# A change to a kernel

A Trainium2 kernel in raw Bass. Each change is traced through the code before it is run; then its result is given, and at the end why.

## The inputs

From the reference program:

~~~python
kernel_name = 'mk_sandwich_d1_jaxref_r8_2ba04a'
_drawn_inputs = setup_inputs
def setup_inputs(seed: int=0):
    np.random.seed(seed)
    _w = jnp.asarray
    def _L0_attn_setup():
        import jax, jax.numpy as jnp
        import numpy as np
        DIM = 512
        N_HEADS = 32
        N_KV_HEADS = 8
        HEAD_DIM = DIM // N_HEADS
        N_REP = N_HEADS // N_KV_HEADS
        THETA = 10000.0
        B, S = (4, 128)
        def _rope_cos_sin(seq_len):
            freqs = 1.0 / THETA ** (jnp.arange(0, HEAD_DIM, 2, dtype=jnp.float32) / HEAD_DIM)
            t = jnp.arange(seq_len, dtype=jnp.float32)
            ang = jnp.outer(t, freqs)
            return (jnp.cos(ang), jnp.sin(ang))
        def _apply_rope(x, cos, sin):
            xr = x[..., 0::2]
            xi = x[..., 1::2]
            c = cos[None, :, None, :]
            s = sin[None, :, None, :]
            out_r = xr * c - xi * s
            out_i = xr * s + xi * c
            return jnp.stack([out_r, out_i], axis=-1).reshape(x.shape)
        key = jax.random.key(seed)
        ks = jax.random.split(key, 5)
        sc = 1.0 / np.sqrt(DIM).astype(np.float32)
        x = jax.random.normal(ks[0], (B, S, DIM), jnp.float32)
        wq = jax.random.normal(ks[1], (DIM, N_HEADS * HEAD_DIM), jnp.float32) * sc
        wk = jax.random.normal(ks[2], (DIM, N_KV_HEADS * HEAD_DIM), jnp.float32) * sc
        wv = jax.random.normal(ks[3], (DIM, N_KV_HEADS * HEAD_DIM), jnp.float32) * sc
        wo = jax.random.normal(ks[4], (N_HEADS * HEAD_DIM, DIM), jnp.float32) * sc
        return {'x': x, 'wq': wq, 'wk': wk, 'wv': wv, 'wo': wo}
    _L0_attn_in = _L0_attn_setup()
    def _L0_ffn_setup():
        import jax, jax.numpy as jnp
        import numpy as np
        BATCH, TOK, DIM, OUT = (4, 256, 512, 512)
        E, R, TOP_K = (8, 16, 2)
        SCALING = 16.0 / R
        key = jax.random.key(seed)
        ks = jax.random.split(key, 6)
        return {'x': jax.random.normal(ks[0], (BATCH, TOK, DIM), dtype=jnp.float32), 'W_base': jax.random.normal(ks[1], (OUT, DIM), dtype=jnp.float32) / np.sqrt(DIM), 'b_base': jax.random.normal(ks[2], (OUT,), dtype=jnp.float32) * 0.01, 'W_gate': jax.random.normal(ks[3], (E, DIM), dtype=jnp.float32) * 0.01, 'A': jax.random.normal(ks[4], (E, R, DIM), dtype=jnp.float32) / np.sqrt(DIM), 'B': jax.random.normal(ks[5], (OUT, OUT // OUT * R * 0 + R), dtype=jnp.float32)[None].repeat(E, 0) * 0.0 + jax.random.normal(ks[5], (E, OUT, R), dtype=jnp.float32) * 0.02}
    _L0_ffn_in = _L0_ffn_setup()
    _d = {'L0_attn_x': _L0_attn_in['x'], 'L0_attn_wq': _L0_attn_in['wq'], 'L0_attn_wk': _L0_attn_in['wk'], 'L0_attn_wv': _L0_attn_in['wv'], 'L0_attn_wo': _L0_attn_in['wo'], 'L0_ffn_W_base': _L0_ffn_in['W_base'], 'L0_ffn_b_base': _L0_ffn_in['b_base'], 'L0_ffn_W_gate': _L0_ffn_in['W_gate'], 'L0_ffn_A': _L0_ffn_in['A'], 'L0_ffn_B': _L0_ffn_in['B']}
    _x0 = _d['L0_attn_x']
    _d['L0_attn_x'] = jax.random.normal(jax.random.fold_in(jax.random.key(seed), 1), (4, 256, 512), dtype=_x0.dtype)
    del _x0
    return _d
def setup_inputs(seed=0):
    import zlib
    import numpy as np
    out = dict(_drawn_inputs(seed))
    spreads = {}
    factors = {'L0_ffn_b_base': 8.0}
    for name, (base, spread) in spreads.items():
        noise = np.random.default_rng([zlib.crc32(name.encode()), seed]).standard_normal(out[name].shape)
        drawn = base * np.exp(spread * noise) if base else spread * noise
        out[name] = jnp.asarray(drawn.astype(out[name].dtype))
    for name, factor in factors.items():
        out[name] = (out[name] * factor).astype(out[name].dtype)
    return out
~~~

## The kernel

This version passes the check below. Parts that the changes do not touch are left out, as marked.

~~~python
from contextlib import ExitStack
import numpy as np
import concourse.bass as bass
from concourse import mybir
F32 = mybir.dt.float32
F32R = mybir.dt.float32r
BF16 = mybir.dt.bfloat16
U32 = mybir.dt.uint32
ALU = mybir.AluOpType
ACT = mybir.ActivationFunctionType
AX = mybir.AxisListType
P = 128
BATCH, SEQ, DIM = 4, 256, 512
HEADS, KV_HEADS, HEAD_DIM = 32, 8, 16
REP = HEADS // KV_HEADS
FREQS = HEAD_DIM // 2
EXPERTS, RANK = 8, 16
EPS = 1e-5
TOKENS = BATCH * SEQ
TILES = TOKENS // P
KC = DIM // P
HALF = TOKENS // 2
GROUP_KV = 4
GROUP_HEADS = GROUP_KV * REP
GROUPS = BATCH * KV_HEADS // GROUP_KV
UNITS = BATCH * KV_HEADS
PARTS = 3
MAX_PARTS = 2
RUNS = ((0, 3), (3, 2), (5, 1))
TERMS = 6
SROWS = TERMS * HEAD_DIM
TROWS = SROWS + MAX_PARTS
RING = 4
PRING = 8
ST_LAG = 9
MAX_LAG = 6
PV_LAG = 14
STEPS = 4 * (GROUPS - 1) + PV_LAG + 3
VECTOR_OUT = 5
EARLY = {UNITS + ST_LAG - 1: 0, STEPS - 2: 1}
EARLY_OUT = {UNITS + 1: 0, UNITS + ST_LAG - 1: 1}
# ... lines 42 to 44 left out
SPLIT_WEIGHTS = {15 + j: j for j in range(8)}
CAT = DIM + EXPERTS * RANK + EXPERTS
CATH = CAT // 2
YB = DIM - CATH
MASKED = -(2.0 ** 127)
def build(nc, x, wq, wk, wv, wo, wcat, lora_b, bias, tables, ident, maskq, iota, out):
    ctx = ExitStack()
    with ctx:
        place = {}
        def sb(name, shape, dt=F32):
            place[name] = nc.sbuf_base
            return ctx.enter_context(nc.sbuf_tensor(name, shape, dt))
        def over(name, shape, region, column):
            return nc.alloc_sbuf_tensor_at(name, shape, F32R, offset=place[region] + 4 * column)
        def sem(name):
            return ctx.enter_context(nc.semaphore(name))
# ... lines 61 to 123 left out
        ps = ctx.enter_context(nc.psum_tensor("ps", [P, 8, 512], F32))
        q_scr = nc.dram_tensor("q_scr", [2, SROWS, GROUP_HEADS, TOKENS], BF16, kind="Internal").ap()
        k_scr = nc.dram_tensor("k_scr", [2, SROWS, KV_HEADS, HALF], BF16, kind="Internal").ap()
        o_scr = nc.dram_tensor("o_scr", [GROUPS, P, REP * SEQ], F32, kind="Internal").ap()
        r_scr = nc.dram_tensor("r_scr", [GROUPS, 64, 64], F32, kind="Internal").ap()
# ... lines 129 to 206 left out
        SETS = [(0, 0), "K", (0, 1), (1, 0), (1, 1)]
        SET_BANKS = [(2, 3), (4, 5), (6, 7), (2, 3), (4, 5)]
        set_of = {s: i for i, s in enumerate(SETS)}
        WRITES_Q = WRITES_K = 16 * 2 * len(RUNS)
        quarters = [(w[:, j, :], h[:, j, :], l[:, j, :]) for w, h, l in ((wo_sb, wo_h, wo_l), (wcat_sb, wcat_h, wcat_l))
                    for j in range(4)]
        def wait_o(engine, count):
            late = count - 2 * VECTOR_OUT
            engine.wait_ge(o_ready[late > 0], late if late > 0 else count)
        def copy_o(engine, copy, gi, qt):
            engine.wait_ge(o_psum, 2 * gi + qt + 1)
            if gi >= 2 and qt == 0:
                engine.wait_ge(o_stored[gi % 2], 16 * (gi // 2))
            copy(o_sb[:, gi % 2, :, qt * P:(qt + 1) * P], ps[:, 6 + qt, :].rearrange("p (r n) -> p r n", r=REP))\
                .then_inc(o_ready[gi >= VECTOR_OUT], 1)
        block = ctx.enter_context(nc.Block())
        @block.sync
        def _(sp):
# ... lines 225 to 241 left out
            def write_q(i):
                half, g = SETS[i]
                dst = q_scr[g].rearrange("(s i f) h n -> i (f h) s n", s=TERMS, i=2)
                for ri in range(2):
                    if i == 4:
                        sp.wait_ge(late_low, ri + 1)
                    else:
                        sp.wait_ge(part_l[ri], i + 1)
                    sp.wait_ge(part_m, 2 * i + 1 + ri)
                    for first, count in RUNS:
                        sp.dma_start(dst[ri, :, first:first + count, half * HALF:(half + 1) * HALF],
                                     parts[:, i % 2, ri, 0:count, :]).then_inc(scr_written[i], 16)
# ... lines 254 to 264 left out
                    rows = parts[half * 64:half * 64 + 64, i % 2, ri, part:part + 1, :]
                    sp.dma_start(dst[ri, :, first:first + count, :], rows.broadcast_to([64, count, HALF]))\
                        .then_inc(k_written[half], 16)
            def wait_ring(gi):
                if gi >= RING:
                    sp.wait_ge(t_psum, 2 * GROUP_KV * (gi - RING + 1))
                elif gi >= 2:
                    sp.wait_ge(xnt_psum, TILES)
            def load_q(gi):
                b, g = divmod(gi, 2)
                sp.wait_ge(scr_written[set_of[b // 2, g]], WRITES_Q)
                wait_ring(gi)
                sp.dma_start(qst[0:SROWS, gi % RING, :, :], q_scr[g, :, :, b * SEQ:(b + 1) * SEQ])\
                    .then_inc(qk_loaded[gi % RING], 16)
            def load_k(gi):
                b, g = divmod(gi, 2)
                sp.wait_ge(k_written[b // 2], WRITES_K)
                wait_ring(gi)
                sp.dma_start(kst[0:SROWS, gi % RING, :, :],
                             k_scr[b // 2, :, g * GROUP_KV:(g + 1) * GROUP_KV, (b % 2) * SEQ:(b % 2 + 1) * SEQ])\
                    .then_inc(qk_loaded[gi % RING], 16)
            def stack_max(gi):
                sp.wait_ge(mrow_ready, gi + 1)
                for part in range(MAX_PARTS):
                    sp.dma_start(qst[SROWS + part:SROWS + part + 1, gi % RING, :, :],
                                 mrow[part * GROUP_HEADS:(part + 1) * GROUP_HEADS, gi % 2, :])\
                        .then_inc(mrow_stacked[gi % 2], 16)
            def send_out(gi):
                wait_o(sp, 2 * gi + 2)
                sp.dma_start(o_scr[gi], o_sb[:, gi % 2, :, :].rearrange("p r n -> p (r n)"))\
                    .then_inc(o_stored[gi % 2], 16)
            def fetch_out(gi):
                b, g = divmod(gi, 2)
                rows = slice(64 * g, 64 * g + 64)
                src = o_scr[gi].rearrange("(j e) n -> j e n", j=GROUP_KV)
                sp.wait_ge(o_stored[gi % 2], 16 * (gi // 2 + 1))
                if gi >= 2:
                    sp.wait_ge(rden_ready, gi - 1)
                sp.dma_start(den_pk[rows, :], src[:, HEAD_DIM, :].rearrange("j (c n) -> j c n", n=64))\
                    .then_inc(den_loaded[gi % 4], 16)
                sp.dma_start(attn_t[rows, b, :], src[:, 0:HEAD_DIM, :]).then_inc(num_loaded[gi % 4], 16)
            def store_rden(gi):
                sp.wait_ge(rden_ready, gi + 1)
                sp.dma_start(r_scr[gi], rden_pk[64 * (gi % 2):64 * (gi % 2) + 64, :]).then_inc(rden_stored[gi % 2], 16)
            def spread_rden(gi):
                b, g = divmod(gi, 2)
                sp.wait_ge(rden_stored[g], 16 * (b + 1))
                if b >= 1:
                    sp.wait_ge(attn_ready, b)
                src = r_scr[gi].rearrange("(j c) n -> j (c n)", j=GROUP_KV)
                sp.dma_start(rden_bc[64 * g:64 * g + 64, :],
                             src.unsqueeze(1).broadcast_to([GROUP_KV, HEAD_DIM, REP * SEQ])).then_inc(rden_loaded[gi % 4], 16)
            write_q(0)
            load_q(0)
            load_q(2)
            for part in range(PARTS):
                for half in range(2):
                    write_k(part, half)
            load_k(0)
            load_k(1)
            write_q(2)
            load_q(1)
            load_k(2)
            load_k(3)
            load_q(3)
            write_q(3)
            for n in range(MAX_LAG, STEPS + 5):
                for lag, count, what in ((MAX_LAG, GROUPS, stack_max), (PV_LAG + 3, GROUPS, send_out),
                                         (PV_LAG + 4, GROUPS, fetch_out), (PV_LAG + 6, GROUPS, store_rden),
                                         (PV_LAG + 7, GROUPS, spread_rden)):
                    gi, r = divmod(n - lag, 4)
                    if r == 0 and 0 <= gi < count:
                        what(gi)
                if n == WRITE_4:
                    write_q(4)
                gi, r = divmod(n - ST_LAG - 4, 4)
                if r == 0 and 0 <= gi < GROUPS - RING:
                    load_k(gi + RING)
                    load_q(gi + RING)
            for t in range(TILES):
                if t < TILES - 1:
                    sp.wait_ge(out_ready, t + 1)
                else:
                    sp.wait_ge(last_ready, 1)
                sp.dma_start(out[t * P:(t + 1) * P, :], out_sb[:, t % 2, :]).then_inc(out_stored[t % 2], 16)
            for i in range(2):
                sp.wait_ge(out_stored[i], 16 * TILES // 2)
        @block.gpsimd
        def _(pool):
            pool.memset(eps_sb[:, :], EPS).then_inc(pool_const, 1)
            pool.memset(v_aug[:, :, :, :], 0.0).then_inc(pool_const, 1)
            pool.wait_ge(pool_const, 2)
            pool.memset(v_aug[:, :, :, HEAD_DIM:HEAD_DIM + 1], 1.0).then_inc(pool_const, 1)
            pool.wait_ge(pool_const, 3)
            pool.memset(kst[SROWS:TROWS, :, :, :], 1.0).then_inc(pool_const, 1)
            pool.wait_ge(pool_const, 4)
            for i in range(len(SETS) - 1):
                a = i % 2
                pool.wait_ge(rope_mul, i + 1)
                if i >= 2:
                    pool.wait_ge(part_l[1], i - 1)
                    pool.wait_ge(part_h, 2 * (i - 2) + 2)
                pool.tensor_tensor(rot[:, a, 1, :], rope_t[:, a, 2, :], rope_t[:, a, 3, :], ALU.add).then_inc(rot_i, 1)
                pool.wait_ge(rot_i, i + 1)
                pool.wait_ge(part_h, 2 * i + 2)
                pool.tensor_tensor(resid[:, a, 1, :], rot[:, a, 1, :], parts[:, a, 1, 0, :], ALU.subtract)\
                    .then_inc(resid1[1], 1)
                pool.wait_ge(resid1[1], i + 1)
                pool.wait_ge(part_m, 2 * i + 2)
                pool.tensor_tensor(parts[:, a, 1, 2, :], resid[:, a, 1, :], parts[:, a, 1, 1, :], ALU.subtract)\
                    .then_inc(part_l[1], 1)
            def rotate_late():
                cos, sin = (tab_sb[:, j, :].unsqueeze(1).broadcast_to([P, 2, SEQ]) for j in range(2))
                re, im = (late_set[:, i, :].rearrange("p (b n) -> p b n", b=2) for i in range(2))
                pool.wait_ge(late_copied, 2)
                for j, (val, table) in enumerate(((re, cos), (im, sin), (re, sin), (im, cos))):
                    pool.tensor_tensor(late_mul[:, j, :].rearrange("p (b n) -> p b n", b=2), val, table, ALU.mult)\
                        .then_inc(late_multiplied, 1)
                for i, op in enumerate((ALU.subtract, ALU.add)):
                    pool.wait_ge(late_multiplied, 2 * i + 2)
                    pool.tensor_tensor(late_rot[:, i, :], late_mul[:, 2 * i, :], late_mul[:, 2 * i + 1, :], op)\
                        .then_inc(late_rotated, 1)
            def leave_late():
                for i in range(2):
                    pool.wait_ge(late_rotated, i + 1)
                    pool.wait_ge(part_h, 2 * 4 + 1 + i)
                    pool.tensor_tensor(late_resid[i], late_rot[:, i, :], parts[:, 0, i, 0, :], ALU.subtract)\
                        .then_inc(late_left, 1)
            def low_late():
                for i in range(2):
                    pool.wait_ge(late_left, i + 1)
                    pool.wait_ge(part_m, 2 * 4 + 1 + i)
                    pool.tensor_tensor(parts[:, 0, i, 2, :], late_resid[i], parts[:, 0, i, 1, :], ALU.subtract)\
                        .then_inc(late_low, 1)
            def divide(b):
                for g in range(2):
                    pool.wait_ge(num_loaded[(2 * b + g) % 4], 16 * (b // 2 + 1))
                    pool.wait_ge(rden_loaded[(2 * b + g) % 4], 16 * (b // 2 + 1))
                pool.tensor_tensor(attn_t[:, b, :], attn_t[:, b, :], rden_bc[:, :], ALU.mult).then_inc(attn_ready, 1)
            def attn_low_part(b):
                pool.wait_ge(attn_high, b + 1)
                pool.tensor_tensor(attn_l[:, b, :], attn_t[:, b, :], attn_h[:, b % 2, :].bitcast(F32), ALU.subtract)\
                    .then_inc(attn_low, 1)
            def residuals(s):
                t5 = s - 5
                if 0 <= t5 < TILES - 1:
                    pool.wait_ge(z2_ready, t5 + 1)
                    if t5 >= 2:
                        pool.wait_ge(out_stored[t5 % 2], 16 * (t5 // 2))
                    pool.tensor_tensor(out_sb[:, t5 % 2, :], x_sb[:, t5, :], z2[:, t5 % 2, :], ALU.add)\
                        .then_inc(out_ready, 1)
                if s < TILES:
                    pool.wait_ge(z1_ready, s + 1)
                    pool.tensor_tensor(x_sb[:, s, :], x_sb[:, s, :], z1[:, s % 2, :], ALU.add).then_inc(x1_ready, 1)
            for n in range(STEPS):
                u = n - ST_LAG
                if 0 <= u < UNITS:
                    pool.wait_ge(exp_done, 2 * u + 2)
                    blocks = probs[:, u % PRING, 0:3:2, :].rearrange("p a (r q) -> p a r q", r=REP)
                    pool.affine_select(out=blocks, in_=blocks, compare_op=ALU.is_ge, fill=0.0, base=0,
                                       pattern=[[0, 2], [0, REP], [1, P]], channel_multiplier=-1)\
                        .then_inc(probs_masked, 1)
                if n == ROTATE_4:
                    rotate_late()
                if n == SPLIT_HIGH_4:
                    leave_late()
                if n == SPLIT_MIDDLE_4:
                    low_late()
                if n in EARLY:
                    residuals(EARLY[n])
                b, r = divmod(n - PV_LAG - 12, 8)
                if r == 0 and 0 <= b < BATCH - 1:
                    divide(b)
                if r == 2 and 0 <= b < BATCH - 2:
                    attn_low_part(b)
                if n in SPLIT_WEIGHTS:
                    j = SPLIT_WEIGHTS[n]
                    pool.wait_ge(weight_high, j + 1)
                    whole, high, low = quarters[j]
                    pool.tensor_tensor(low, whole, high.bitcast(F32), ALU.subtract).then_inc(weight_low, 1)
            for s in range(2, TILES + 5):
                residuals(s)
                if s == 3:
                    divide(BATCH - 1)
                if s in (2, 4):
                    attn_low_part(BATCH - 3 + s // 2)
        @block.scalar
        def _(act):
            act.wait_ge(pool_const, 1)
            def bring_table(k, t):
                nc.scalar.activation(unused[:, k, t:t + 1], eps_sb[:, 0:1], (ACT.Exp, ACT.Sqrt)[k])
            bring_table(1, TILES)
            def sqrt(k, t):
                act.wait_ge(var_ready[k], t + 1)
                nc.scalar.activation(std[:, k, t:t + 1], mv[:, k, t, 1:2], ACT.Sqrt, bias=eps_sb[:, 0:1])\
                    .then_inc(std_ready[k], 1)
            def copy_xnt(t):
                act.wait_ge(xnt_psum, t + 1)
                nc.scalar.copy(xn_t[:, :, t * P:(t + 1) * P], ps[:, t % 2, :].rearrange("p (c n) -> p c n", c=KC))\
                    .then_inc(xnt_ready, 1)
            def split_high(i):
                a = i % 2
                for ri, ready in enumerate((rot_r, rot_i)):
                    if i == 4:
                        act.wait_ge(late_rotated, ri + 1)
                    else:
                        act.wait_ge(ready, i + 1)
                    if i >= 2:
                        if SETS[i - 2] == "K":
                            act.wait_ge(k_written[0], WRITES_K)
                            act.wait_ge(k_written[1], WRITES_K)
                        else:
                            act.wait_ge(scr_written[i - 2], WRITES_Q)
                    nc.scalar.copy(parts[:, a, ri, 0, :], (late_rot if i == 4 else rot[:, a])[:, ri, :])\
                        .then_inc(part_h, 1)
            def split_middle(i):
                a = i % 2
                for ri in range(2):
                    if i == 4:
                        act.wait_ge(late_left, ri + 1)
                    else:
                        act.wait_ge(resid1[ri], i + 1)
                    nc.scalar.copy(parts[:, a, ri, 1, :], late_resid[ri] if i == 4 else resid[:, a, ri, :])\
                        .then_inc(part_m, 1)
            def copy_v(g):
                act.wait_ge(v_psum, g + 1)
                act.wait_ge(pool_const, 3)
                for i in range(4):
                    last = nc.scalar.copy(v_aug[:, 4 * g + i, :, 0:HEAD_DIM],
                                          ps[:, 6 + g, i * P:(i + 1) * P].rearrange("p (h d) -> p h d", d=HEAD_DIM))
                last.then_inc(v_ready, 1)
            sqrt(0, 0)
            for t in range(1, 4):
                sqrt(0, t)
                copy_xnt(t - 1)
            sqrt(0, 4)
            copy_xnt(3)
# ... lines 502 to 512 left out
            def normalise(k, t, dst, src, ready):
                nc.scalar.activation(dst, src, ACT.Identity, scale=rstd[:, k, t:t + 1],
                                     bias=nmr[:, k, t:t + 1]).then_inc(ready, 1)
            def attn_high_part(b):
                act.wait_ge(attn_ready, b + 1)
                if b == 0:
                    act.wait_ge(late_rotated, 2)
                if b >= 2:
                    act.wait_ge(wo_psum, 2 * (b - 2) + 2)
                    act.wait_ge(attn_high, b)
                nc.scalar.copy(attn_h[:, b % 2, :], attn_t[:, b, :]).then_inc(attn_high, 1)
            def high_of_transpose(t):
                act.wait_ge(xn1t_psum, t + 1)
                if t >= 2:
                    act.wait_ge(cat_psum, t - 1)
                nc.scalar.copy(xn1_h[:, t % 2, :, :], ps[:, 2, :].rearrange("p (c n) -> p c n", c=KC))\
                    .then_inc(xn1_high, 1)
            def tile_step(s):
                t1, t2, t3, t4, t5 = (s - lag for lag in range(1, 6))
                if 0 <= t2 < TILES and s >= TILES:
                    high_of_transpose(t2)
                if 0 <= t3 < TILES:
                    act.wait_ge(gap_ready, t3 + 1)
                    nc.scalar.activation(gate[:, t3 % 2, 1:2], gate[:, t3 % 2, 0:1], ACT.Exp).then_inc(gexp_ready, 1)
                    bring_table(1, t3)
                if 0 <= t2 < TILES and s < TILES:
                    high_of_transpose(t2)
                if 0 <= t5 < TILES - 1:
                    act.wait_ge(scaled[3], t5 + 1)
                    if t5 >= 2:
                        act.wait_ge(out_ready, t5 - 1)
                    normalise(3, t5, z2[:, t5 % 2, :], y_sb[:, t5 % 2, :], z2_ready)
                if 0 <= t1 < TILES:
                    sqrt(2, t1)
                if s < TILES:
                    sqrt(1, s)
                    act.wait_ge(scaled[1], s + 1)
                    if s >= 2:
                        act.wait_ge(x1_ready, s - 1)
                    normalise(1, s, z1[:, s % 2, :], ps[:, (s + 1) % 2, :], z1_ready)
                if 0 <= t3 < TILES:
                    act.wait_ge(hwt_psum, t3 + 1)
                    if t3 >= 2:
                        act.wait_ge(y_psum, t3 - 1)
                    nc.scalar.copy(hw_t[:, t3 % 2, :], ps[:, 3, 0:P]).then_inc(hwt_ready, 1)
                if 0 <= t4 < TILES:
                    sqrt(3, t4)
                if 0 <= t2 < TILES:
                    bring_table(0, t2)
            for n in range(STEPS):
                u = n - ST_LAG
                if 0 <= u < UNITS:
                    act.wait_ge(t_psum, 2 * u + 1)
                    if u == 0:
                        act.wait_ge(proj_psum, len(SETS))
                        act.wait_ge(v_psum, 2)
                    if u == 2:
                        act.wait_ge(rot_r, 4)
                        act.wait_ge(rot_i, 4)
                    if u == 5:
                        act.wait_ge(part_l[0], 4)
                        act.wait_ge(part_l[1], 4)
                    if u >= PRING:
                        act.wait_ge(o_psum, 2 * ((u - PRING) // 4 + 1))
                    nc.scalar.activation(probs[:, u % PRING, 0, :], ps[:, 3, :], ACT.Exp,
                                         scale=float(HEAD_DIM) ** -0.5).then_inc(exp_done, 1)
                    act.wait_ge(t_psum, 2 * u + 2)
                    nc.scalar.activation(probs[:, u % PRING, 1:3, :], ps[:, 4:6, :], ACT.Exp,
                                         scale=float(HEAD_DIM) ** -0.5).then_inc(exp_done, 1)
                gi, r = divmod(n - MAX_LAG, 4)
                if r == 0 and 0 <= gi < GROUPS:
                    act.wait_ge(mt_psum, gi + 1)
                    if gi >= 2:
                        act.wait_ge(mrow_stacked[gi % 2], 16 * MAX_PARTS * (gi // 2))
                    nc.scalar.copy(mrow[0:MAX_PARTS * GROUP_HEADS, gi % 2, :],
                                   ps[0:MAX_PARTS * GROUP_HEADS, 0, 0:P].bitcast(BF16)).then_inc(mrow_ready, 1)
                gi, r = divmod(n - PV_LAG, 4)
                if r in (0, 2) and 0 <= gi < VECTOR_OUT:
                    copy_o(act, nc.scalar.copy, gi, r // 2)
                if n in SPLIT_WEIGHTS:
                    j = SPLIT_WEIGHTS[n]
                    if j == 0:
                        act.wait_ge(late_loaded, 80)
                    if j == 4:
                        act.wait_ge(scr_written[3], WRITES_Q)
                        act.wait_ge(scr_written[4], WRITES_Q)
                    whole, high, low = quarters[j]
                    nc.scalar.copy(high, whole).then_inc(weight_high, 1)
                if n == PV_LAG + 13:
                    attn_high_part(0)
                if n == ROTATE_4:
                    act.wait_ge(proj_psum, len(SETS))
                    for i in range(2):
                        nc.scalar.copy(late_set[:, i, :], ps[:, SET_BANKS[4][i], :]).then_inc(late_copied, 1)
                if n == SPLIT_HIGH_4:
                    split_high(4)
                if n == SPLIT_MIDDLE_4:
                    split_middle(4)
                if n in EARLY:
                    tile_step(EARLY[n])
            for s in range(2, TILES + 5):
                tile_step(s)
                if s in (2, 4):
                    attn_high_part(BATCH - 3 + s // 2)
        @block.vector
        def _(dve):
            chained = [0]
            def link(*instructions):
                for ins in instructions:
                    ins.then_inc(dve_chain, 1)
                chained[0] += len(instructions)
                dve.wait_ge(dve_chain, chained[0])
            def ln_stats(k, t, src):
                link(nc.vector.bn_stats(stats[:, k, t, :], src))
                nc.vector.bn_aggr(mv[:, k, t, :], stats[:, k, t, :]).then_inc(var_ready[k], 1)
            def ln_scale(k, t):
                dve.wait_ge(std_ready[k], t + 1)
                link(nc.vector.reciprocal(rstd[:, k, t:t + 1], std[:, k, t:t + 1]))
                nc.vector.scalar_tensor_tensor(out=nmr[:, k, t:t + 1], in0=mv[:, k, t, 0:1], scalar=-1.0,
                                               in1=rstd[:, k, t:t + 1], op0=ALU.mult, op1=ALU.mult)\
                    .then_inc(scaled[k], 1)
            def ln_apply(k, t, dst, src):
                return nc.vector.tensor_scalar(dst, src, mv[:, k, t, 0:1], rstd[:, k, t:t + 1],
                                               ALU.subtract, ALU.mult)
            def input_norm(t):
                ln_scale(0, t)
                ln_apply(0, t, xn_sb[:, t, :], x_sb[:, t, :]).then_inc(xn_ready, 1)
            for t in range(TILES):
                dve.wait_ge(x_loaded[t], 16)
                ln_stats(0, t, x_sb[:, t, :])
                if t >= 1:
                    input_norm(t - 1)
            input_norm(TILES - 1)
            dve.wait_ge(ident_loaded, 16)
            dve.wait_ge(mask_loaded, 16)
            nc.vector.tensor_copy(ident_bf[:, :], ident_sb[:, :]).then_inc(bf_const, 1)
            nc.vector.tensor_copy(mask_bf[:, :, :], mask_f[:, :].unsqueeze(1).broadcast_to([P, REP, P]))\
                .then_inc(bf_const, 1)
            dve.wait_ge(tab_loaded, 16)
            def rope(i, step):
                a = i % 2
                if step == 0:
                    tab = 2 if SETS[i] == "K" else 0
                    cos, sin = (tab_sb[:, tab + j, :].unsqueeze(1).broadcast_to([P, 2, SEQ]) for j in range(2))
                    re, im = (ps[:, bank, :].rearrange("p (b n) -> p b n", b=2) for bank in SET_BANKS[i])
                    dve.wait_ge(proj_psum, i + 1)
                    if i >= 2:
                        dve.wait_ge(rot_r, i - 1)
                        dve.wait_ge(rot_i, i - 1)
                    for j, (val, table) in enumerate(((re, cos), (im, sin), (re, sin), (im, cos))):
                        last = nc.vector.tensor_tensor(rope_t[:, a, j, :].rearrange("p (b n) -> p b n", b=2), val,
                                                       table, ALU.mult)
                    last.then_inc(rope_mul, 1)
                elif step == 1:
                    dve.wait_ge(rope_mul, i + 1)
                    if i >= 2:
                        dve.wait_ge(part_l[0], i - 1)
                    nc.vector.tensor_tensor(rot[:, a, 0, :], rope_t[:, a, 0, :], rope_t[:, a, 1, :], ALU.subtract)\
                        .then_inc(rot_r, 1)
                    dve.wait_ge(part_h, 2 * i + 1)
                    nc.vector.tensor_tensor(resid[:, a, 0, :], rot[:, a, 0, :], parts[:, a, 0, 0, :], ALU.subtract)\
                        .then_inc(resid1[0], 1)
                else:
                    dve.wait_ge(resid1[0], i + 1)
                    dve.wait_ge(part_m, 2 * i + 1)
                    nc.vector.tensor_tensor(parts[:, a, 0, 2, :], resid[:, a, 0, :], parts[:, a, 0, 1, :],
                                            ALU.subtract).then_inc(part_l[0], 1)
# ... lines 680 to 682 left out
            rope(3, 0)
            def invert(gi):
                rows = slice(64 * (gi % 2), 64 * (gi % 2) + 64)
                dve.wait_ge(den_loaded[gi % 4], 16 * (gi // 4 + 1))
                if gi >= 2:
                    dve.wait_ge(rden_stored[gi % 2], 16 * (gi // 2))
                nc.vector.reciprocal(rden_pk[rows, :], den_pk[rows, :]).then_inc(rden_ready, 1)
            def gating_choice(t):
                ga = gate[:, t % 2, :]
                logits = ps[:, 5 + 2 * (t % 2), YB + EXPERTS * RANK:CATH]
                dve.wait_ge(cat_psum, t + 1)
                link(nc.vector.tensor_copy(ga[:, 48:56], logits))
                link(nc.vector.max(ga[:, 8:16], ga[:, 48:56]))
                nc.vector.tensor_tensor(ga[:, 0:1], ga[:, 9:10], ga[:, 8:9], ALU.subtract).then_inc(gap_ready, 1)
                link(nc.vector.max_index(gate_i[:, t % 2, :], ga[:, 8:16], ga[:, 48:56]))
                link(nc.vector.tensor_copy(ga[:, 16:18], gate_i[:, t % 2, 0:2]))
# ... lines 699 to 716 left out
            def add_bias(t):
                xb = 4 + 2 * (t % 2)
                dve.wait_ge(y_psum, t + 1)
                if t >= 2:
                    dve.wait_ge(z2_ready, t - 1)
                nc.vector.tensor_tensor(y_sb[:, t % 2, 0:CATH], ps[:, xb, 0:CATH], bias_sb[:, 0:CATH], ALU.add)
                nc.vector.tensor_tensor(y_sb[:, t % 2, CATH:DIM], ps[:, xb + 1, 0:YB], bias_sb[:, CATH:DIM],
                                        ALU.add).then_inc(y_ready, 1)
            def tile_step(s):
                t1, t2, t3, t4 = (s - lag for lag in range(1, 5))
                if 0 <= t3 < TILES:
                    gating_choice(t3)
                if t3 == TILES - 1:
                    gating_weights(t3)
                if 0 <= t4 < TILES:
                    add_bias(t4)
                if 0 <= t1 < TILES:
                    dve.wait_ge(x1_ready, t1 + 1)
                    ln_stats(2, t1, x_sb[:, t1, :])
                if 0 <= t3 < TILES - 1:
                    gating_weights(t3)
                if s < TILES:
                    dve.wait_ge(wo_psum, s + 1)
                    ln_stats(1, s, ps[:, (s + 1) % 2, :])
                if 0 <= t2 < TILES:
                    dve.wait_ge(xn1_high, t2 + 1)
                    if t2 >= 2:
                        dve.wait_ge(cat_psum, t2 - 1)
                    nc.vector.tensor_tensor(xn1_l[:, t2 % 2, :, :], ps[:, 2, :].rearrange("p (c n) -> p c n", c=KC),
                                            xn1_h[:, t2 % 2, :, :].bitcast(F32), ALU.subtract).then_inc(xn1_low, 1)
                if s < TILES:
                    ln_scale(1, s)
                if 0 <= t1 < TILES:
                    ln_scale(2, t1)
                    if t1 >= 2:
                        dve.wait_ge(xn1t_psum, t1 - 1)
                    ln_apply(2, t1, xn1_sb[:, t1 % 2, :], x_sb[:, t1, :]).then_inc(xn1_ready, 1)
                if 0 <= t4 < TILES:
                    dve.wait_ge(y_ready, t4 + 1)
                    ln_stats(3, t4, y_sb[:, t4 % 2, :])
                    if t4 < TILES - 1:
                        ln_scale(3, t4)
                    else:
                        dve.wait_ge(std_ready[3], TILES)
                        link(nc.vector.reciprocal(rstd[:, 3, t4:t4 + 1], std[:, 3, t4:t4 + 1]))
                        dve.wait_ge(out_ready, t4 - 1)
                        link(ln_apply(3, t4, z2[:, t4 % 2, :], y_sb[:, t4 % 2, :]))
                        dve.wait_ge(out_stored[t4 % 2], 16 * (t4 // 2))
                        nc.vector.tensor_tensor(out_sb[:, t4 % 2, :], x_sb[:, t4, :], z2[:, t4 % 2, :], ALU.add)\
                            .then_inc(last_ready, 1)
            for n in range(STEPS):
                gi, k = divmod(n, GROUP_KV)
                if n < UNITS:
                    heads = slice(k * REP, (k + 1) * REP)
                    dve.wait_ge(s0_psum, n + 1)
                    nc.vector.tensor_reduce(nmax[:, gi % 2, 0, heads], ps[:, 0, :].rearrange("p (r k) -> p r k", r=REP),
                                            AX.X, ALU.max, negate=True).then_inc(s0_free, 1)
                    dve.wait_ge(s12_psum, n + 1)
                    nc.vector.tensor_reduce(nmax[:, gi % 2, 1, heads],
                                            ps[:, 1:3, :].rearrange("p a (r k) -> p r a k", r=REP),
                                            AX.XY, ALU.max, negate=True).then_inc(s12_free, 1)
                if k == 0 and 1 <= gi <= GROUPS:
                    full = nmax[:, (gi - 1) % 2, :, :]
                    high, low = (nmax_p[:, :, j, :] for j in range(MAX_PARTS))
                    dve.wait_ge(s12_free, n)
                    if gi >= 2:
                        dve.wait_ge(mt_psum, gi - 1)
                    link(nc.vector.tensor_copy(high, full))
                    nc.vector.tensor_tensor(low, full, high, ALU.subtract).then_inc(nmax_split, 1)
                if n in ROPE_3:
                    rope(3, ROPE_3[n])
                if n == PV_LAG + 21:
                    dve.wait_ge(attn_ready, 2)
                    dve.wait_ge(attn_high, 1)
                    nc.vector.tensor_copy(attn_h[:, 1, :], attn_t[:, 1, :]).then_inc(attn_high, 1)
                gi, r = divmod(n - PV_LAG, 4)
                if r in (0, 2) and VECTOR_OUT <= gi < GROUPS:
                    copy_o(dve, nc.vector.tensor_copy, gi, r // 2)
                gi, r = divmod(n - PV_LAG - 6, 4)
                if r == 0 and 0 <= gi < GROUPS - 1:
                    invert(gi)
                if n in EARLY:
                    tile_step(EARLY[n])
            dve.wait_ge(late_loaded, 80)
            for s in range(2, TILES + 4):
                tile_step(s)
                if s == 2:
                    invert(GROUPS - 1)
        @block.tensor
        def _(pe):
            pe.wait_ge(ident_loaded, 16)
            def turn_x(t):
                pe.wait_ge(xn_ready, t + 1)
                if t >= 2:
                    pe.wait_ge(xnt_ready, t - 1)
                for c in range(KC):
                    last = nc.tensor.transpose(ps[:, t % 2, c * P:(c + 1) * P], xn_sb[:, t, c * P:(c + 1) * P],
                                               ident_sb[:, :])
                last.then_inc(xnt_psum, 1)
            def project(i, first=0, count=2 * KC):
                if i >= 3:
                    pe.wait_ge(rope_mul, i - 2)
                if SETS[i] == "K":
                    pe.wait_ge(wk_loaded, 16)
                    pe.wait_ge(xnt_ready, TILES)
                    for ri in range(2):
                        for c in range(KC):
                            for half in range(2):
                                last = nc.tensor.matmul(ps[64 * half:64 * half + 64, SET_BANKS[i][ri], :],
                                                        wk_sb[:, c, 64 * ri:64 * ri + 64],
                                                        xn_t[:, c, half * HALF:(half + 1) * HALF],
                                                        start=(c == 0), stop=(c == KC - 1))
                else:
                    half, g = SETS[i]
                    pe.wait_ge(wq_loaded[g], 16)
                    if i == 2:
                        pe.wait_ge(v_ready, 2)
                    pe.wait_ge(xnt_ready, 4 * half + 4)
                    for m in range(first, first + count):
                        ri, c = divmod(m, KC)
                        col = (2 * g + ri) * P
                        last = nc.tensor.matmul(ps[:, SET_BANKS[i][ri], :], wq_sb[:, c, col:col + P],
                                                xn_t[:, c, half * HALF:(half + 1) * HALF],
                                                start=(c == 0), stop=(c == KC - 1))
                if first + count == 2 * KC:
                    last.then_inc(proj_psum, 1)
            def project_v(t):
                pe.wait_ge(wv_loaded, 16)
                pe.wait_ge(xnt_ready, t + 1)
                for c in range(KC):
                    last = nc.tensor.matmul(ps[:, 6 + t // 4, (t % 4) * P:(t % 4 + 1) * P],
                                            xn_t[:, c, t * P:(t + 1) * P], wv_sb[:, c, :],
                                            start=(c == 0), stop=(c == KC - 1))
                if t % 4 == 3:
                    last.then_inc(v_psum, 1)
            def turn_and_project_v(first):
                for t in range(first, first + 4):
                    turn_x(t)
                    if t > first:
                        project_v(t - 1)
                project_v(first + 3)
            turn_and_project_v(0)
            project(0)
            turn_and_project_v(4)
            for i in range(1, 4):
                project(i)
            project(4, 0, 2 * KC - sum(MATMULS_4))
            def scores(n):
                gi, k = divmod(n, GROUP_KV)
                slot = gi % RING
                if k == 0:
                    pe.wait_ge(qk_loaded[slot], 32 * (gi // RING + 1))
                if n == 0:
                    pe.wait_ge(bf_const, 2)
# ... lines 871 to 873 left out
                else:
                    pe.wait_ge(s0_free, n)
                gj, r = divmod(n - MAX_LAG - 1, 4)
                if r == 0 and 0 <= gj < GROUPS:
                    pe.wait_ge(mrow_ready, gj + 1)
                nc.tensor.matmul(ps[:, 0, :], ident_bf[:, :], mask_bf[:, :, :].rearrange("p r k -> p (r k)"),
# ... lines 880 to 886 left out
            def scores_more(n):
                gi, k = divmod(n, GROUP_KV)
                slot = gi % RING
                if n >= 1:
# ... lines 891 to 900 left out
            def turn_max(gi, n):
                pe.wait_ge(nmax_split, gi + 1)
                pe.wait_ge(s0_free, min(n + 1, UNITS))
                for qt in range(2):
                    last = nc.tensor.transpose(ps[0:MAX_PARTS * GROUP_HEADS, 0, qt * 64:(qt + 1) * 64].bitcast(BF16),
                                               nmax_p[:, qt, :, :].rearrange("p a h -> p (a h)"), ident_bf[:, :])
                last.then_inc(mt_psum, 1)
            def scores_t(u):
                gi, k = divmod(u, GROUP_KV)
                slot = gi % RING
                if k == 0:
# ... lines 912 to 914 left out
                for j, (kt, qt) in enumerate(((0, 0), (0, 1), (1, 1))):
                    if u >= 1 and j < 2:
                        pe.wait_ge(exp_done, 2 * u - 1 + j)
                    last = nc.tensor.matmul(ps[:, 3 + j, :], kst[0:TROWS, slot, k, kt * P:(kt + 1) * P],
# ... lines 919 to 922 left out
            def attend(gi, piece):
                b, g = divmod(gi, 2)
                qt, kt = ((0, 0), (1, 0), (1, 1))[piece]
                pe.wait_ge(probs_masked, 4 * gi + 4)
                if gi >= 1 and kt == 0:
                    wait_o(pe, 2 * gi - 1 + qt)
                for j in range(GROUP_KV):
# ... lines 930 to 936 left out
            def project_out(t):
# ... lines 938 to 940 left out
                if t == 1:
                    pe.wait_ge(mrow_ready, GROUPS)
                pe.wait_ge(attn_low, t // 2 + 1)
                if t >= 2:
# ... lines 945 to 953 left out
            def turn_mid(t):
                pe.wait_ge(xn1_ready, t + 1)
                if t >= 1:
                    pe.wait_ge(xn1_low, t)
                for c in range(KC):
                    last = nc.tensor.transpose(ps[:, 2, c * P:(c + 1) * P], xn1_sb[:, t % 2, c * P:(c + 1) * P],
                                               ident_sb[:, :])
                last.then_inc(xn1t_psum, 1)
            def base_down_router(t, term):
# ... lines 963 to 969 left out
                for hf in range(2):
                    for c in range(KC):
                        last = nc.tensor.matmul(ps[:, 4 + 2 * (t % 2) + hf, 0:CATH], act_part[:, t % 2, c, :],
                                                w[:, c, hf * CATH:(hf + 1) * CATH], start=(term == 0 and c == 0),
                                                stop=(term == 2 and hf == 1 and c == KC - 1), skip_group_check=True)
                if term == 2:
                    last.then_inc(cat_psum, 1)
            def turn_hw(t):
                pe.wait_ge(hw_ready, t + 1)
                if t >= 1:
                    pe.wait_ge(hwt_ready, t)
                nc.tensor.transpose(ps[:, 3, 0:P], hw[:, t % 2, :], ident_sb[:, :]).then_inc(hwt_psum, 1)
            def up_projection(t):
                pe.wait_ge(hwt_ready, t + 1)
                nc.tensor.matmul(ps[:, 4 + 2 * (t % 2), 0:CATH], hw_t[:, t % 2, :], lora_b_sb[:, 0:CATH],
                                 start=False, stop=True, skip_group_check=True)
                nc.tensor.matmul(ps[:, 5 + 2 * (t % 2), 0:YB], hw_t[:, t % 2, :], lora_b_sb[:, CATH:DIM],
                                 start=False, stop=True, skip_group_check=True).then_inc(y_psum, 1)
            def tile_step(s):
                t2, t3 = s - 2, s - 3
                if s == 2:
                    project_out(s)
                    pe.wait_ge(exp_done, 2 * UNITS)
                    wait_o(pe, 2 * GROUPS)
                if 0 <= t2 < TILES:
                    turn_mid(t2)
                if 3 <= s < TILES:
                    project_out(s)
                if 0 <= t2 < TILES:
                    base_down_router(t2, 0)
                if 0 <= t3 < TILES:
                    turn_hw(t3)
                if 0 <= t2 < TILES:
                    base_down_router(t2, 1)
                    base_down_router(t2, 2)
                if 0 <= t3 < TILES:
                    up_projection(t3)
            for n in range(STEPS):
                if n < UNITS:
                    scores(n)
# ... lines 1010 to 1013 left out
                if n < len(MATMULS_4):
                    project(4, 2 * KC - sum(MATMULS_4[n:]), MATMULS_4[n])
                gi, r = divmod(n - MAX_LAG, 4)
                if r == 0 and 0 <= gi < GROUPS:
                    turn_max(gi, n)
                gi, r = divmod(n - PV_LAG, 4)
                if r < 3 and 0 <= gi < GROUPS:
                    attend(gi, r)
                if n in EARLY_OUT:
# ... lines 1023 to 1025 left out
def rotary_tables():
    freqs = 1.0 / np.float32(10000.0) ** (np.arange(0, HEAD_DIM, 2, dtype=np.float32) / HEAD_DIM)
    angles = (np.arange(SEQ, dtype=np.float32)[:, None] * freqs.astype(np.float32)[None]).astype(np.float32)
    rows_q = np.arange(P) // GROUP_HEADS
    rows_k = (np.arange(P) % 64) // KV_HEADS
    return np.stack([f(angles).T[rows] for rows in (rows_q, rows_k) for f in (np.cos, np.sin)], axis=1)\
        .astype(np.float32)
def kernel(L0_attn_x, L0_attn_wq, L0_attn_wk, L0_attn_wv, L0_attn_wo, L0_ffn_W_base, L0_ffn_b_base, L0_ffn_W_gate,
# ... lines 1034 to 1036 left out
    def arr(a):
        return np.asarray(a)
# ... lines 1039 to 1045 left out
    arrays = {
# ... lines 1047 to 1049 left out
        "iota": np.tile(np.arange(EXPERTS, dtype=np.float32), (P, 1)),
# ... lines 1051 to 1053 left out
    args = [nc.dram_tensor(n, a.shape, mybir.dt.from_np(a.dtype), kind="ExternalInput").ap() for n, a in arrays.items()]
    out = nc.dram_tensor("out", [TOKENS, DIM], F32, kind="ExternalOutput").ap()
# ... lines 1056 to 1059 left out
~~~

## The check

Each version is built for the chip and then run in the instruction-level simulator with its race detector on. The run must end, and the outputs must be finite and agree with the reference within bounds. A version can fail by a data race, a semaphore race, a deadlock, NaN or inf, wrong values, a read of memory that it has not written, or a refusal by the build. The simulator fills memory that was never written with NaN and refuses most reads of bytes that still belong to an earlier tile.

## Change 1, to the kernel above

~~~diff
--- before.py
+++ after.py
@@ -328,10 +328,10 @@
             load_k(3)
             load_q(3)
             write_q(3)
-            for n in range(MAX_LAG, STEPS + 5):
+            for n in range(MAX_LAG, STEPS + 7):
                 for lag, count, what in ((MAX_LAG, GROUPS, stack_max), (PV_LAG + 3, GROUPS, send_out),
-                                         (PV_LAG + 4, GROUPS, fetch_out), (PV_LAG + 6, GROUPS, store_rden),
-                                         (PV_LAG + 7, GROUPS, spread_rden)):
+                                         (PV_LAG + 4, GROUPS, fetch_out), (PV_LAG + 8, GROUPS, store_rden),
+                                         (PV_LAG + 9, GROUPS, spread_rden)):
                     gi, r = divmod(n - lag, 4)
                     if r == 0 and 0 <= gi < count:
                         what(gi)
@@ -432,7 +432,7 @@
                     low_late()
                 if n in EARLY:
                     residuals(EARLY[n])
-                b, r = divmod(n - PV_LAG - 12, 8)
+                b, r = divmod(n - PV_LAG - 14, 8)
                 if r == 0 and 0 <= b < BATCH - 1:
                     divide(b)
                 if r == 2 and 0 <= b < BATCH - 2:
@@ -598,7 +598,7 @@
                         act.wait_ge(scr_written[4], WRITES_Q)
                     whole, high, low = quarters[j]
                     nc.scalar.copy(high, whole).then_inc(weight_high, 1)
-                if n == PV_LAG + 13:
+                if n == PV_LAG + 15:
                     attn_high_part(0)
                 if n == ROTATE_4:
                     act.wait_ge(proj_psum, len(SETS))
@@ -785,14 +785,14 @@
                     nc.vector.tensor_tensor(low, full, high, ALU.subtract).then_inc(nmax_split, 1)
                 if n in ROPE_3:
                     rope(3, ROPE_3[n])
-                if n == PV_LAG + 21:
+                if n == PV_LAG + 23:
                     dve.wait_ge(attn_ready, 2)
                     dve.wait_ge(attn_high, 1)
                     nc.vector.tensor_copy(attn_h[:, 1, :], attn_t[:, 1, :]).then_inc(attn_high, 1)
                 gi, r = divmod(n - PV_LAG, 4)
                 if r in (0, 2) and VECTOR_OUT <= gi < GROUPS:
                     copy_o(dve, nc.vector.tensor_copy, gi, r // 2)
-                gi, r = divmod(n - PV_LAG - 6, 4)
+                gi, r = divmod(n - PV_LAG - 8, 4)
                 if r == 0 and 0 <= gi < GROUPS - 1:
                     invert(gi)
                 if n in EARLY:
~~~

### Trace

1. The diff, in order.
   - SP loop: the bound goes from STEPS + 5 to STEPS + 7, `store_rden` moves from lag PV_LAG + 6 to + 8, and `spread_rden` from + 7 to + 9. This touches rden_pk, r_scr, rden_bc, rden_ready, rden_stored and rden_loaded.
   - Pool: the offset for `divide` and `attn_low_part` goes from 12 to 14. This touches attn_t, attn_l, attn_ready and attn_low.
   - Scalar: `attn_high_part(0)` moves from PV_LAG + 13 to + 15 (attn_h slot 0, attn_high).
   - Vector: the attn_h slot 1 copy moves from PV_LAG + 21 to + 23.
   - Vector: `invert` moves from lag PV_LAG + 6 to + 8 (den_pk, rden_pk, rden_ready).

2. Constants: GROUPS = 32 // 4 = 8, UNITS = 32, and STEPS = 4·7 + 14 + 3 = 45. The four compute engine loops therefore run n = 0..44. The diff lengthens only SP's loop.

3. SP: does the new range hold every call? `range(6, 52)` gives n = 6..51. `send_out(gi)` is at 17 + 4gi (last 45), `fetch_out` at 18 + 4gi (last 46), `store_rden` at 22 + 4gi (last 50) and `spread_rden` at 23 + 4gi (last 51). All eight of each are issued.

4. The SP order changes: at n = 22 + 4gi the tuple now runs `fetch_out(gi+1)` ahead of `store_rden(gi)`. Could that overwrite den_pk too soon? `sp.wait_ge(rden_ready, gi - 1)` makes fetch 2 wait for one inversion, so invert(0) is done before rows 0–63 are refilled. Fetch 3 waits for 2 and fetch 7 for 6. The reuse is guarded by a count rather than by issue order, so it stays ordered.

5. Could the new SP order form a cycle early on? Fetch 2 (n = 26) needs o_stored from send_out(2) and rden_ready ≥ 1 from invert(0), which is at vector n = 22 and needs only fetch 0 (SP n = 18). Store 1 (SP n = 26) needs invert(1) at vector n = 26, which needs fetch 1 (SP n = 22). Spread 1 is at SP n = 27. No cycle appears here.

6. Pool trips: n − 28 = 8b puts divide at 28, 36 and 44 for b = 0, 1, 2, the last trip still inside 0..44. `attn_low_part` (r == 2, b < 2) falls at 30 and 38, also inside. `divide(3)` stays in the tail at s == 3.
   - divide(0) needs spreads 0 and 1 (last at SP n = 27).
   - divide(1) needs spreads 2 and 3 (SP n = 31 and 35). Spread 2 waits for attn_ready ≥ 1, which divide(0) gives.
   - divide(2) needs spreads 4 and 5 (SP n = 39 and 43). Spread 4 waits for attn_ready ≥ 2, given by divide(1).

7. Scalar and vector parts of attn_h: `attn_high_part(0)` at n = 29 follows divide(0) through `act.wait_ge(attn_ready, b + 1)`, and attn_low_part(0) at pool n = 30 waits for attn_high ≥ 1. The vector copy at n = 37 waits for attn_ready ≥ 2 and attn_high ≥ 1, and pool n = 38 waits for attn_high ≥ 2.

8. Are the early projections reached before their inputs can come? EARLY_OUT is {33: 0, 40: 1}; the call lines there are left out, but `project_out` prints `pe.wait_ge(attn_low, t // 2 + 1)`. Tiles 0 and 1 need attn_low ≥ 1, from pool n = 30. Pool n = 30 needs exp_done for u = 21, scalar n = 29 and the spread at SP n = 27, none of which needs PE n = 33. That closes.

9. Vector `invert`: `divmod(n - PV_LAG - 8, 4)` with `r == 0 and 0 <= gi < GROUPS - 1`. The first trip is n = 22 for gi = 0, a middle one n = 34 for gi = 3, and gi = 5 comes at n = 42. For gi = 6 the trip would be n = 22 + 24 = 46. Does the loop reach 46? `for n in range(STEPS)` ends at 44. Under the old lag gi = 6 fell at 20 + 24 = 44, exactly the last trip. So invert(6) is now never issued.

10. Does the tail make up for it? After the loop vector has only `if s == 2: invert(GROUPS - 1)`, which is invert(7). The calls are then gi = 0..5 and 7. `rden_ready` is incremented in `invert` alone among the printed lines, once per call, so its final value is 7.

11. What does SP meet? Fetch 7 (n = 46) needs rden_ready ≥ 6, satisfied by invert(5). `store_rden(6)` at n = 46 waits for `rden_ready, gi + 1` = 7.
    - Vector reaches invert(7) after tile_step(2), whose wo_psum ≥ 3 needs project_out(2) and attn_low ≥ 2, from pool n = 38.
    - invert(7) needs den_loaded[3] ≥ 32 (fetches 3 and 7, both issued by then) and rden_stored[1] ≥ 48 (stores 1, 3, 5). It runs and raises rden_ready to 7.

12. Store 6 then passes on the increment of invert(7). It sends rden_pk rows 0–63, which still hold the reciprocals of group 4. Are these bytes unwritten or contested? invert(4) wrote them and invert(7) writes rows 64–127, so neither an unwritten read nor a race follows; the values for group 6 would be finite but wrong.

13. Spread 6 (n = 47) waits for rden_stored[0] ≥ 64 (stores 0, 2, 4, 6) and attn_ready ≥ 3 (divide(2), pool n = 44). Both come. `store_rden(7)` at n = 50 waits for rden_ready ≥ 8. The value stays at 7 for good, so SP stops here.

14. The consequence: spread 7 is never sent, and `divide(3)` waits for ever for rden_loaded[3] ≥ 32, since only spread 3 has raised it. attn_ready stays at 3, so `attn_high_part(3)` and with it attn_low ≥ 4 never come, and project_out(6) holds PE. SP never reaches the output DMAs, which follow its loop, so nothing is written out.

15. Weighing: the stale store for group 6 is met first but is silent, because no output leaves SP. The wait for rden_ready ≥ 8 cannot be met on any schedule, and the left-out lines belong to other helpers and setup. The moved accesses otherwise stay ordered by their semaphores. The forecast is a hang with SP at `sp.wait_ge(rden_ready, gi + 1)` for gi = 7.

Verdict before the run: it deadlocks (chance of passing: 2 in 100).

### Result

The version deadlocked.

~~~text
DeadlockException: Deadlock detected!
simulate(): machine quiescent with 20 timeline(s) still parked — deadlock:
  core 0 I-1506: parked on SemWait { wait: SyncWait { sync_type: semaphore, id: 201, ant_name: Some("x1_ready"), wait_mode: sem_ge_imm, wait_value: Some(5), wait_reg: None }, receive_overhead_ns: 7 }
  core 0 I-292: parked on SemWait { wait: SyncWait { sync_type: semaphore, id: 187, ant_name: Some("rden_ready"), wait_mode: sem_ge_imm, wait_value: Some(8), wait_reg: None }, receive_overhead_ns: 0 }
  core 0 I-3038: parked on SemWait { wait: SyncWait { sync_type: semaphore, id: 204, ant_name: Some("xn1_high"), wait_mode: sem_ge_imm, wait_value: Some(4), wait_reg: None }, receive_overhead_ns: 12 }
  core 0 I-493: parked on SemWait { wait: SyncWait { sync_type: semaphore, id: 193, ant_name: Some("rden_loaded3"), wait_mode: sem_ge_imm, wait_value: Some(32), wait_reg: None }, receive_overhead_ns: 35 }
[cut]
~~~

## Trying a fix

Steps 9 to 13 already found this fault: I-292, parked on `rden_ready` at 8, is `store_rden(7)`, and I-493, parked on `rden_loaded3` at 32, is `divide(3)`. The printed message is cut. The repair must supply `invert(6)`, which the new lag puts at n = 46, between the vector loop and `invert(7)`.

~~~diff
--- before.py
+++ after.py
@@ -798,4 +798,5 @@
                 if n in EARLY:
                     tile_step(EARLY[n])
+            invert(GROUPS - 2)
             dve.wait_ge(late_loaded, 80)
             for s in range(2, TILES + 4):
~~~

Eight inversions, in order, bring `rden_ready` to 8. `invert(6)` needs fetch 6 and stores 0, 2 and 4, all on SP by n = 42, and nothing there needs the vector tail. Store 6 then sends group 6's own values. `fetch_out(4)` still follows `spread_rden(2)`, so its uncounted increment stays ordered after `divide(0)`'s waits; fetches 6 and 7 likewise follow `spread_rden(4)`. Overlaid memory in left-out lines, touched by the moved copies, is the small remaining risk. Chance of passing: 90 in 100.

The patched version passed the check.

The pass confirms that `invert(6)` was the missing inversion, and the change keeps its later lags; the patched version was not run on a chip. It cures the fault. It does place group 6's waits ahead of `late_loaded` and `tile_step(2)`, where just before `invert(7)` would also do. The cause credits steps 9 to 13 with "I-493, parked on `rden_loaded3` at 32, is `divide(3)`"; that is step 14.

## Why change 1 failed

The rule is arithmetic over a semaphore count: a wait for 8 needs eight increments, and `rden_ready` gets one per `invert` call. It comes from the code. Before the change the offset of 6 put group 6 exactly on the loop's last trip, n = 44, and the tail needed to add only group 7.

A chip would hang too (not run): the debugging-hangs page of the Trainium skill lists unsatisfiable semaphore waits as a cause.

The trace in hindsight. The trace reached the real cause. Step 9 decided it; steps 10 and 13 carried it to the wait for 8, and step 14 to the stalled `divide(3)`.

One clause of step 14 is false: PE is held before `project_out(6)`. Pool stops in `divide(3)` at s == 3, so `residuals(4)` never raises `x1_ready` to 5, and vector parks on it in `tile_step(5)`. Scalar stops in `attn_high_part(3)` after `tile_step(4)`, so `xn1_high` never reaches 4. Vector's own wait for that 4 comes after the one on `x1_ready`, so the parked wait is likely PE's, in the left-out start of `base_down_router(3, 0)` at s == 5. Even past it, `turn_mid(4)` would lack the fifth `xn1_ready`, ahead of `project_out(6)`. The verdict does not rest on that clause.

Step 12's second fault, group 4's stale reciprocals stored for group 6, is not named by the message; in the patched version `invert(6)` runs before the count reaches 7, so it is gone. Step 8 rested partly on the left-out `EARLY_OUT` body, and step 14 on `project_out`, only partly printed; neither carries the verdict.

To carry over. When a change delays a step inside a fixed-length software-pipelined loop, recompute the last trip of each moved call against that engine's own loop bound and against what its tail issues, then compare the total increments with the largest wait.
